# A change to a kernel

A Trainium2 kernel in raw Bass. Each change is traced through the code before it is run; then its result is given, and at the end why.

## The inputs

From the reference program:

~~~python
kernel_name = 'mk_conv_preact_d2_conv_nchw32_f63137'
_drawn_inputs = setup_inputs
def setup_inputs(seed: int = 0):
    np.random.seed(seed)
    _w = jnp.asarray
    def _rec_inputs():
        import jax
        import jax.numpy as jnp
        _gk = jax.random.key(seed)
        x = 7.22e-05 + 1 * jax.random.normal(jax.random.fold_in(_gk, 1), (4, 32, 256, 256), jnp.float32)
        return x
    x = _rec_inputs()
    def _L0_conv_setup():
        import jax, jax.numpy as jnp
        import numpy as np
        PI = np.pi
        EPS_A = 0.0001
        def _frft_1d(x, a):
            a = jnp.clip(a, EPS_A, 2.0 - EPS_A)
            N = x.shape[-1]
            x = jnp.fft.ifftshift(x, axes=-1)
            alpha = a * PI / 2.0
            tan_a2 = jnp.tan(a * PI / 4.0)
            sin_a = jnp.sin(alpha)
            n = jnp.arange(N, dtype=jnp.float32) - N // 2
            c1 = jnp.exp(-1j * PI * n ** 2 * tan_a2 / N)
            c2 = jnp.exp(-1j * PI * n ** 2 / (N * sin_a))
            y = jnp.fft.ifft(jnp.fft.fft(x * c1, axis=-1) * c2, axis=-1)
            y = y * c1 / jnp.sqrt(jnp.abs(sin_a) + 1e-12)
            return jnp.fft.fftshift(y, axes=-1)
        def _frft2d(x, ax, ay):
            y = _frft_1d(x, ay)
            y = jnp.swapaxes(_frft_1d(jnp.swapaxes(y, -1, -2), ax), -1, -2)
            return y
        key = jax.random.key(seed)
        kx, = jax.random.split(key, 1)
        B, C, H, W = (4, 32, 256, 256)
        x = jax.random.normal(kx, (B, C, H, W), dtype=jnp.float32)
        alpha = jnp.float32(0.5)
        w = jnp.zeros((C, 2 * C), dtype=jnp.float32)
        w = w.at[jnp.arange(C), jnp.arange(C)].set(1.0)
        return {'x': x, 'alpha': alpha, 'w': w}
    _L0_conv_all = _L0_conv_setup()
    _L0_conv_in = {k: v for k, v in _L0_conv_all.items() if k in ('alpha', 'w', )}
    del _L0_conv_all
    def _L1_conv_setup():
        import jax, jax.numpy as jnp
        import numpy as np
        key = jax.random.key(seed)
        k1, k2 = jax.random.split(key)
        x = jax.random.normal(k1, (8, 32, 252, 252), dtype=jnp.float32)
        weight = jax.random.normal(k2, (32, 32, 5, 5), dtype=jnp.float32)
        return {'x': x, 'weight': weight}
    _L1_conv_all = _L1_conv_setup()
    _L1_conv_in = {k: v for k, v in _L1_conv_all.items() if k in ('weight', )}
    del _L1_conv_all
    return {
        "x": x,
        "L0_conv_alpha": _L0_conv_in["alpha"],
        "L0_conv_w": _L0_conv_in["w"],
        "L1_conv_weight": _L1_conv_in["weight"],
    }
def setup_inputs(seed=0):
    import zlib
    import numpy as np
    out = dict(_drawn_inputs(seed))
    spreads = {}
    factors = {}
    for name, (base, spread) in spreads.items():
        noise = np.random.default_rng([zlib.crc32(name.encode()), seed]).standard_normal(out[name].shape)
        drawn = base * np.exp(spread * noise) if base else spread * noise
        out[name] = jnp.asarray(drawn.astype(out[name].dtype))
    for name, factor in factors.items():
        out[name] = (out[name] * factor).astype(out[name].dtype)
    return out
~~~

## The kernel

This version passes the check below. Parts that the changes do not touch are left out, as marked.

~~~python
from contextlib import ExitStack
import numpy as np
import concourse.bass as bass
from concourse import mybir
P = 128
F32 = mybir.dt.float32
F16 = mybir.dt.float16
I32 = mybir.dt.int32
ALU = mybir.AluOpType
ACT = mybir.ActivationFunctionType
AX_X = mybir.AxisListType.X
PI = float(np.float32(np.pi))
# ... lines 13 to 23 left out
def frft_conv_kernel(nc, x, alpha, grid_sq, dft_cos, dft_sin, mix_w, conv_w, tap, quad_mean, out, x1_dram):
    B, C, H, W = x.shape
    Q = P // C
    NPAIR = C // 2
    NB = H // P
    EW, OW = W // 2 + 1, W // 2 - 1
    NBLK = H // Q + 1
    NUNIT = NBLK // 2 + 1
    HALF = NUNIT // 2
    ROWS = (HALF * 2 * Q, HALF * 2 * Q + Q)
    RMAX = ROWS[1]
    EXT = H + 4
    WP = W + 4
# ... lines 37 to 41 left out
    CB = 5
    assert P == Q * C and NB == 2 and NBLK == 65 and NUNIT == 33 and NOUT == 2 * HALF
    with ExitStack() as ctx:
# ... lines 45 to 47 left out
        arena = sb("arena", [P, 8 * RMAX * C // 2])
        Zflat = arena[:, :].bitcast(F16).rearrange("p (l n) -> p l n", l=8)
        Z = arena[:, :].bitcast(F16).rearrange("p (t k r c) -> p t k r c", t=2, k=4, c=C)
        dft = arena[:, 0:1024].rearrange("p (s k m) -> p s k m", s=2, k=2)
        kern = arena[:, 1024:3072].rearrange("p (s k n) -> p s k n", s=2, k=2)
        part_tmp = arena[:, 3072:6144].rearrange("p (i n) -> p i n", n=256)
        parts = arena[:, 6144:7680].rearrange("p (j n) -> p j n", j=3)
        g_sum = arena[:, 7680:8192]
        grid = arena[:, 8192:8712].rearrange("p (i n) -> p i n", i=2)
# ... lines 57 to 67 left out
        raw = sb("raw", [P, 2, 2, NB, W])
        fold = sb("fold", [P, 2, 2, 2, NB, P])
        split = sb("split", [P, 4, 2, 2, 2, NB, P], F16)
        res = sb("res", [P, 4, 2, W])
        trf = sb("trf", [P, 4, 2, 2, W])
        odd = sb("odd", [P, 2, 2, 2 * OW])
        sq = sb("sq", [P, 2, 2, 2, W])
        convw_raw = sq[:, :].rearrange("p a b c w -> p (a b c w)")[:, 0:3 * KT * P]\
            .rearrange("p (s k m) -> p s k m", s=3, k=KT)
        mag = sb("mag", [P, 4, 2, W])
# ... lines 78 to 83 stand in the diff
        sc = sb("sc", [P, 16])
        bst1 = sb("bst1", [P, C, 6])
        mv1 = sb("mv1", [P, NPAIR, 2])
        gn1 = sb("gn1", [P, 6, NPAIR])
        bst2 = sb("bst2", [P, NBLK, 6])
        gn2 = sb("gn2", [P, 16])
        wmax = sb("wmax", [P, 3])
        names = """primed consts_in first_in0 first_in1 parts_done gcol_hi gcol_lo gcol_ready setup_p setup_v setup_a setup_mm g_ready mid_in link raw_in0 raw_in1 norm_own norm_done raw_n raw_hi raw_lo
            s1_mm s1_free z_hi zmid_in s2_mm y_free odd_done sq_done sum_done r_done d_done rec_done u_done at_done
            sgn_done ang_done mix_mm x1_done st2_done res_in0 res_in1 res_in2 res_in3 x1_out0 x1_out1 x1_out2 x1_out3
            st_in0 st_in1 st1_done st1_v st1_p st1_a gn2_v gn2_p gn2_a w_in w_ready link1 link2
            xc_in xc_pad xc_n xc_extra xc_dif xc_hi xc_lo cv_mm cv_part cv_free cv_out0 cv_out1""".split()
        S = {n: ctx.enter_context(nc.semaphore(n)) for n in names}
        raw_in = [S["raw_in0"], S["raw_in1"]]
        res_in = [S[f"res_in{i}"] for i in range(4)]
        x1_out = [S[f"x1_out{i}"] for i in range(4)]
        st_in = [S["st_in0"], S["st_in1"]]
        first_in = [S["first_in0"], S["first_in1"]]
        cv_out = [S["cv_out0"], S["cv_out1"]]
# ... lines 103 to 109 left out
        PRIME = {"raw_n": 2, "raw_lo": 2, "s1_free": 4, "y_free": 2, "cv_free": 2, "cv_part": 2, "cv_out0": 64, "cv_out1": 64,
                 "st1_done": 2, "xc_lo": 1, "w_ready": 1, "x1_out0": 16, "x1_out1": 16, "x1_out2": 16, "x1_out3": 16}
        def wait(eng, name, n):
            eng.wait_ge(S[name], n + PRIME.get(name, 0))
# ... lines 114 to 116 left out
        def walk(eng, step, n, start, ahead):
            for u, pair in ((0, Pair(0, 0, 0, 0)), (1, Pair(1, 1, 0, 0)), (2, None)):
                start(u)
                step(u, u, pair)
            with eng.Fori(0, 3) as i:
# ... lines 122 to 127 left out
        class Half:
            def __init__(self, b, h, conv, stats):
                self.b, self.h, self.conv, self.stats = b, h, conv, stats
                self.n = HALF + h
                self.first = b * NUNIT + HALF * h
                self.pairs = (b * 2 + h) * NPAIR
                self.chans = (b * 2 + h) * C
                self.rows = ROWS[h]
            def has(self, v):
# ... lines 137 to 146 stand in the diff
                    return None
                return p
        def batches(eng, half, last_conv):
            def batch(b, conv, stats):
                half(Half(b, 0, conv, stats))
                half(Half(b, 1, conv, stats))
            batch(0, False, True)
            with eng.Fori(1, B - 1) as b:
                batch(b, True, True)
            batch(B - 1, True, False)
            last_conv()
        def after(hf):
            if hf.h == 0:
                return Half(hf.b, 1, hf.conv, hf.stats)
            return Half(hf.b + 1, 0, True, True) if hf.stats else None
        GCOL = ((0, 0, EW), (3 * EW, 1, OW))
        def gcol_part(j):
            base, first, n = GCOL[j]
            part = parts[:, j, :].rearrange("p (i n) -> p i n", i=2)[:, :, first:first + n]
            return (part, *(Gcol[:, t, base + n:base + 3 * n].rearrange("p (i n) -> p i n", i=2) for t in range(2)))
# ... lines 167 to 173 left out
        def _(sp):
            sp.dma_start(grid[:, 0, :], grid_sq).then_inc(S["consts_in"], 16)
            sp.dma_start(sc[:, 0:1], alpha.to_broadcast([P, 1])).then_inc(S["consts_in"], 16)
            sp.dma_start(dft[:, 0, :, :], dft_cos.rearrange("(k p) m -> p k m", p=P)).then_inc(S["consts_in"], 16)
            sp.dma_start(dft[:, 1, :, :], dft_sin.rearrange("(k p) m -> p k m", p=P)).then_inc(S["consts_in"], 16)
            sp.dma_start(mixw[:, :, :], mix_w).then_inc(S["consts_in"], 16)
            sp.dma_start(tapm[:, :, :], tap).then_inc(S["consts_in"], 16)
            sp.dma_start(quadm[:, :], quad_mean).then_inc(S["consts_in"], 16)
            sp.dma_start(convw_raw[:, 0:2], conv_w).then_inc(S["w_in"], 16)
            def load_stats(b, p):
                wait(sp, "st1_done", b * C + 2 * p)
                for k in range(2):
                    sp.dma_start(stat_in[:, k, :], x_stat[bass.ds(b, 1), :, bass.ds(2 * p + k, 1), :]
                                 .rearrange("b p c n -> (b p) (c n)")).then_inc(st_in[k], 16)
            def load_raw(hf, g, k, free=False):
                if not free:
                    wait(sp, "raw_n", hf.pairs + g - 1)
                sp.dma_start(raw[:, k, :, :, :], x_rows[bass.ds(hf.b, 1), :, bass.ds(2 * g, 2), :, :]
                             .rearrange("b p c k w -> (b p) c k w")).then_inc(raw_in[k], 16)
            sp.wait_ge(S["primed"], 1)
            for g in range(C // 4):
                if g >= 2:
                    wait(sp, "st1_done", 4 * (g - 1))
                sp.dma_start(four_channels(g % 2), x_stat[0, :, 4 * g:4 * g + 4, :]).then_inc(first_in[g % 2], 16)
            sp.wait_ge(S["g_ready"], 2)
            sp.wait_ge(S["setup_p"], 1)
            for r, (t, im) in enumerate(((0, 0), (0, 0), (1, 0), (0, 1), (0, 1), (1, 1))):
                first = neg_mid[0:1, t, :] if im else Grow[0:1, t, 1, 0, 1:1 + EW]
                second = Grow[0:1, t, 1, 0 if im else 1, 1:1 + EW]
                sp.dma_start(Gmid[r:r + 1, 0:EW], first).then_inc(S["mid_in"], 16)
                sp.dma_start(Gmid[r:r + 1, EW:2 * EW], second).then_inc(S["mid_in"], 16)
            def load_res(hf, u, s):
                b, h = hf.b, hf.h
                per = 9 if s == 0 else 8
                wait(sp, f"x1_out{s}", b * (16 * per) + 64 * h + 4 * (u - s))
                for q in range(Q):
                    row = 8 * u + (q - 1 + 8 * HALF * h)
                    if isinstance(u, int) and u == 0 and h == 0 and q == 0:
                        rows = x[bass.ds(b, 1), :, 1:4:2, :]
                    elif isinstance(u, int) and u == HALF:
                        r = [H - 1, H - 2, H - 3, 2][q]
                        rows = x[bass.ds(b, 1), :, r:r + 1, :]
                    else:
# ... lines 217 to 225 stand in the diff
                for q in range(Q):
                    sp.dma_start(out[bass.ds(cb, 1), :, bass.ds(16 * c + (4 * k + q), 2, step=8), :]
                                 .rearrange("b c r w -> (b c) r w"), outs[C * q:C * q + C, k, :, :])\
                      .then_inc(cv_out[k], 16)
            def load_weights(cb):
                sp.wait_ge(S["u_done"], (cb + 1) * NUNIT)
                sp.dma_start(convw_raw[:, 0:2], conv_w).then_inc(S["w_in"], 16)
            def start_conv(cb):
                for s in range(4):
                    wait(sp, f"x1_out{s}", (cb + 1) * (16 * (9 if s == 0 else 8)))
                load_chunk(cb, 0)
# ... lines 237 to 242 left out
            def half(hf):
                b = hf.b
                if hf.h == 0 and hf.conv:
                    load_weights(b - 1)
                with sp.Fori(0, NPAIR // 2 - 2) as i:
                    for k in range(2):
                        load_raw(hf, 2 * i + (k + 4), k)
                if hf.h == 0 and hf.conv:
                    start_conv(b - 1)
                load_res(hf, 0, 0)
                sp.wait_ge(S["s1_free"], hf.chans + C + 4)
                for r, (t, ri) in enumerate(((0, 0), (1, 0), (0, 0), (0, 1), (1, 1), (0, 1))):
# ... lines 255 to 261 stand in the diff
                        load_stats(b + 1, u - 3)
                    if hf.has(u - 1) and not (isinstance(u, int) and u == 1):
                        load_res(hf, u - 1, (s + 3) % 4)
                    if hf.has(u - 3):
                        v, t, m = u - 3, (s + 1) % 4, hf.blocks(u - 3)
# ... lines 267 to 287 stand in the diff
            for k in range(4):
                ahead(Half(0, 0, False, True), k)
            batches(sp, half, last)
        @block.gpsimd
        def _(pool):
# ... lines 293 to 298 left out
            for j in range(2):
                part, hi, lo = gcol_part(j)
                ins = nc.gpsimd.tensor_tensor(lo, part, hi, ALU.subtract)
            ins.then_inc(S["gcol_lo"], 1)
            def pair_lo(hf, g, k):
                pool.wait_ge(S["raw_hi"], hf.pairs + g + 1)
                nc.gpsimd.tensor_tensor(split[:, k, 1], fold[:, k % 2], split[:, k, 0], ALU.subtract)\
                    .then_inc(S["raw_lo"], 1)
# ... lines 307 to 322 stand in the diff
                with pool.Fori(0, NPAIR // 4 - 1) as i:
                    for k in range(4):
# ... lines 325 to 330 stand in the diff
                        n = hf.blocks(u)
                        pool.wait_ge(S["sq_done"], hf.first + u + 1)
                        nc.gpsimd.tensor_tensor(sq[:, s % 2, 0, 0:n], sq[:, s % 2, 0, 0:n], sq[:, s % 2, 1, 0:n], ALU.add)\
# ... lines 334 to 337 left out
                        nc.gpsimd.tensor_tensor(ang[:, t, 0:m], trf[:, t, 0:m, 0, :], sq[:, t % 2, 0, 0:m], ALU.mult)\
                            .then_inc(S["u_done"], 1)
                    if hf.has(u):
# ... lines 341 to 356 stand in the diff
        @block.scalar
        def _(act):
            A = nc.scalar
            act.wait_ge(S["setup_v"], 1)
            A.activation(grid[:, 0, :], grid[:, 1, :], ACT.Sin).then_inc(S["setup_a"], 1)
            act.wait_ge(S["setup_v"], 2)
            A.activation(grid[:, 1, :], grid[:, 1, :], ACT.Sin).then_inc(S["setup_a"], 1)
            act.wait_ge(S["parts_done"], 1)
            for j in range(2):
                part, hi, lo = gcol_part(j)
                ins = A.copy(hi, part)
            ins.then_inc(S["gcol_hi"], 1)
            act.wait_ge(S["gcol_lo"], 1)
            for j in range(2):
                _, hi, lo = gcol_part(j)
                for im, to in zip((hi[:, 1, :], lo[:, 1, :]), minus_im(j)):
                    ins = A.activation(to, im, ACT.Copy, scale=-1.0)
            ins.then_inc(S["gcol_ready"], 1)
            def root_of_variance1(b):
                act.wait_ge(S["st1_v"], b * 3 + 3)
                A.activation(gn1[:, 3, :], gn1[:, 1, :], ACT.Sqrt).then_inc(S["st1_a"], 1)
            def root_of_variance2(cb):
                act.wait_ge(S["gn2_v"], cb * 4 + 3)
                A.activation(gn2[:, 5:6], gn2[:, 4:5], ACT.Sqrt).then_inc(S["gn2_a"], 1)
            def pair_hi(hf, g, k):
                wait(act, "raw_n", hf.pairs + g + 1)
                A.copy(split[:, k, 0], fold[:, k % 2]).then_inc(S["raw_hi"], 1)
            def normalise(hf, g, k):
                act.wait_ge(S["link1"], (hf.b + 1) * LINKS1)
# ... lines 386 to 394 stand in the diff
                A.activation(outs[:, k, :, :], psum[:, 5 + 2 * k, :].rearrange("p (j w) -> p j w", j=2),
                             ACT.Identity, bias=gn2[:, 8:9], scale=gn2[:, 9:10]).then_inc(S["cv_part"], 1)
            def ahead(hf, k):
# ... lines 398 to 405 left out
            def half(hf):
                def product_hi(c, s):
                    act.wait_ge(S["s1_mm"], hf.chans + c + 1)
                    A.activation(Z[:, 0, :, 0:hf.rows, bass.ds(c, 1)].rearrange("p k r c -> p k (r c)"),
                                 rows_of(s, hf.rows), ACT.Copy, scale=1.0 / G_SCALE).then_inc(S["z_hi"], 1)
                def pair(g, k):
# ... lines 412 to 414 left out
                    if not isinstance(g, int) or g + AHEAD + 1 < NPAIR:
# ... lines 416 to 418 left out
                turns = 1 if hf.h == 0 and hf.conv else 0
                for k in range(4 * turns):
                    pair(k, k)
                if turns:
                    root_of_variance2(hf.b - 1)
                with act.Fori(turns, NPAIR // 4 - 1) as i:
                    for k in range(4):
                        pair(4 * i + k, k)
                pair(NPAIR - 4, 0)
                if hf.h == 0 and hf.conv:
                    chunk_hi(hf.b - 1, 0, 0)
                for c in range(C - 2 * AHEAD, C):
                    product_hi(c, c % 4)
                def angle(u, s):
                    if hf.has(u - 2):
                        v, t, m = u - 2, (s + 2) % 4, hf.blocks(u - 2)
                        act.wait_ge(S["u_done"], hf.first + v + 1)
                        A.activation(ang[:, t, 0:m], ang[:, t, 0:m], ACT.Arctan).then_inc(S["at_done"], 1)
                        A.activation(trf[:, t, 0:m, 1, :], trf[:, t, 0:m, 1, :], ACT.Sign).then_inc(S["sgn_done"], 1)
                def roots(u, s):
                    if hf.has(u):
                        n = hf.blocks(u)
                        wait(act, "y_free", hf.first + u + 1)
                        A.activation(sq[:, s % 2, 0, 0:n], trf[:, s, 0:n, 0, :], ACT.Square)
                        A.activation(sq[:, s % 2, 1, 0:n], trf[:, s, 0:n, 1, :], ACT.Square).then_inc(S["sq_done"], 1)
                        act.wait_ge(S["sum_done"], hf.first + u + 1)
# ... lines 445 to 450 stand in the diff
                        k = 2 * (s % 2)
                        A.copy(odd[:, s % 2, 0:n, :], psum[:, k:k + n, 2 * EW:512])
                        A.copy(trf[:, s, 0:n, :, 0:EW:EW - 1], psum[:, k:k + n, 0:2 * EW]
# ... lines 454 to 464 stand in the diff
                walk(act, step, hf.n, start, lambda k: ahead(after(hf), k))
            def last():
                root_of_variance2(B - 1)
# ... lines 468 to 477 stand in the diff
            for k in range(4):
                ahead(Half(0, 0, False, True), k)
            batches(act, half, last)
        @block.vector
        def _(dve):
# ... lines 483 to 518 left out
            link(V.tensor_scalar(sc[:, 6:7], acc[:, 0:1], float(W), None, ALU.mult))
# ... lines 520 to 526 left out
            link(V.tensor_scalar(th[:, 0:2], th[:, 0:2], sc[:, 5:6], 1.0 / W, ALU.mult, ALU.mult))
            link(V.tensor_scalar(th[:, 4:260], th[:, 4:260], sc[:, 5:6], 1.0 / W, ALU.mult, ALU.mult))
            link(V.tensor_scalar(th[:, 2:4], th[:, 2:4], sc[:, 7:8], None, ALU.mult))
            link(V.tensor_scalar(kk, th, float(1 / (2 * np.pi)), ROUND, ALU.mult, ALU.add))
            link(V.tensor_scalar(kk, kk, ROUND, None, ALU.subtract))
            for part in (TWO_PI_A, TWO_PI_B, TWO_PI_C):
                link(V.scalar_tensor_tensor(th, kk, -part, th, ALU.mult, ALU.add))
# ... lines 534 to 546 left out
            link(V.tensor_scalar(sc[:, 12:14], cos_[:, 0:2], G_SCALE / W, None, ALU.mult))
            link(V.tensor_scalar(sc[:, 14:16], sin_[:, 0:2], G_SCALE / W, None, ALU.mult))
# ... lines 549 to 557 left out
            for j, (t0, t1, ur, ui, gr, gi) in enumerate(work):
# ... lines 559 to 561 left out
            for j, (t0, t1, ur, ui, gr, gi) in enumerate(work):
                V.scalar_tensor_tensor(ur, psum[:, j, 256:512], sc[:, 14 + j // 2:15 + j // 2], t0, ALU.mult, ALU.add)
                ins = V.scalar_tensor_tensor(ui, psum[:, j, 256:512], sc[:, 12 + j // 2:13 + j // 2], t1,
                                             ALU.mult, ALU.subtract)
# ... lines 566 to 572 left out
            for t0, t1, ur, ui, gr, gi in work:
                V.tensor_tensor(gr, gr, t1, ALU.add)
                ins = V.tensor_tensor(gi, gi, t0, ALU.subtract)
# ... lines 576 to 582 left out
            for j in range(2):
                ins = V.tensor_tensor(Grow[:, 1, j, :, 1:1 + H], rows[j], Grow[:, 0, j, :, 1:1 + H], ALU.subtract)
# ... lines 585 to 591 left out
            def pair_stats(b, p):
                for k in range(2):
                    dve.wait_ge(st_in[k], (b - 1) * (16 * NPAIR) + 16 * p + 16)
                    V.bn_stats(bst1[:, bass.ds(2 * p + k, 1), :].rearrange("p c s -> p (c s)"), stat_in[:, k, :])\
# ... lines 596 to 606 left out
            def mean1(b):
                dve.wait_ge(S["st1_p"], b * 2 + 1)
                link1(V.tensor_copy(gn1[:, 0:2, :], sums1.rearrange("p (g s) -> p s g", s=2)), b, 1)
                link1(V.tensor_tensor(w0, mv1[:, :, 0], mean, ALU.subtract), b, 2)
# ... lines 611 to 632 left out
            def fold_pair(hf, g, k):
                dve.wait_ge(S["link1"], (hf.b + 1) * LINKS1)
                dve.wait_ge(raw_in[k], (hf.pairs + g) * 8 + (16 - 8 * k))
                V.tensor_scalar(raw[:, k, 0], raw[:, k, 0], gn1[:, 4, bass.ds(g, 1)], gn1[:, 5, bass.ds(g, 1)],
                                ALU.mult, ALU.add).then_inc(S["norm_own"], 1)
                wait(dve, "raw_lo", hf.pairs + g - 1)
                for c in range(2):
                    dve.wait_ge(S["norm_done" if c else "norm_own"], hf.pairs + g + 1)
                    a = raw[:, k, c]
                    V.tensor_tensor(fold[:, k, 0, c, :, 1:P], a[:, :, 1:P], a[:, :, W - 1:P:-1], ALU.add)
                    V.tensor_tensor(fold[:, k, 1, c, :, 1:P], a[:, :, 1:P], a[:, :, W - 1:P:-1], ALU.subtract)
                a = raw[:, k].rearrange("p c k w -> p (c k) w")
                e = fold[:, k].rearrange("p f c k w -> p f (c k) w")
                V.tensor_copy(e[:, :, :, 0].rearrange("p f n -> p n f"), a[:, :, 0:P + 1:P]).then_inc(S["raw_n"], 1)
# ... lines 647 to 661 stand in the diff
                    wait(dve, "cv_part", cb * NOUT + 2 * c + (k + 1))
                    V.scalar_tensor_tensor(outs[:, k], psum[:, 6, :].rearrange("p (j w) -> p j w", j=2), gn2[:, 9:10],
                                           outs[:, k], ALU.mult, ALU.add).then_inc(S["cv_free"], 1)
            def spread2(b):
                dve.wait_ge(S["st2_done"], (b + 1) * NBLK)
                link2(V.tensor_copy(bst2[0:C, 0, :], bst2[0:C, NBLK - 1, :]), b, 1)
                V.memset(gn2[:, 4:8], 0.0)
                V.bn_aggr(gn2[:, 0:2], bst2[:, 0:NBLK - 1, :].rearrange("p j s -> p (j s)")).then_inc(S["gn2_v"], 1)
            def mean2(b):
                dve.wait_ge(S["gn2_p"], b * 3 + 1)
                link2(V.tensor_copy(gn2[:, 2:4], sums2[:, 0:2]), b, 2)
                link2(V.tensor_tensor(gn2[:, 6:7], gn2[:, 0:1], gn2[:, 2:3], ALU.subtract), b, 3)
                V.tensor_tensor(gn2[:, 7:8], gn2[:, 6:7], gn2[:, 6:7], ALU.mult).then_inc(S["gn2_v"], 1)
            def var2(b):
                dve.wait_ge(S["gn2_p"], b * 3 + 2)
                dve.wait_ge(S["gn2_v"], b * 4 + 2)
                V.scalar_tensor_tensor(gn2[:, 4:5], sums2[:, 2:3], EPS, gn2[:, 3:4], ALU.add, ALU.add)\
                    .then_inc(S["gn2_v"], 1)
            def scale2(b):
                dve.wait_ge(S["gn2_a"], b + 1)
                dve.wait_ge(S["gn2_v"], b * 4 + 3)
                link2(V.reciprocal(gn2[:, 6:7], gn2[:, 5:6]), b, 4)
                link2(V.tensor_tensor(gn2[:, 6:7], gn2[:, 6:7], gn2[:, 4:5], ALU.mult), b, 5)
                link2(V.tensor_tensor(gn2[:, 6:7], gn2[:, 6:7], gn2[:, 5:6], ALU.add), b, 6)
                link2(V.tensor_scalar(gn2[:, 10:11], gn2[:, 6:7], 0.5, None, ALU.mult), b, 7)
                V.tensor_tensor(wmax[:, 1:2], wmax[:, 0:1], gn2[:, 10:11], ALU.add).then_inc(S["gn2_v"], 1)
                link2(V.reciprocal(gn2[:, 7:8], gn2[:, 10:11]), b, 8)
                link2(V.tensor_scalar(gn2[:, 11:12], gn2[:, 7:8], X_SCALE, None, ALU.mult), b, 9)
                link2(V.scalar_tensor_tensor(gn2[:, 12:13], gn2[:, 2:3], -1.0, gn2[:, 11:12], ALU.mult, ALU.mult), b, 10)
                dve.wait_ge(S["w_in"], (b + 2) * 16)
                V.scalar_tensor_tensor(convw_raw[:, 0:2, 3, :], tapm[:, :, :], gn2[:, 10:11], convw_raw[:, 0:2, 3, :],
                                       ALU.mult, ALU.add).then_inc(S["link2"], 1)
            def factor2(b):
                dve.wait_ge(S["gn2_p"], b * 3 + 3)
                link2(V.tensor_scalar(gn2[:, 13:14].bitcast(I32), sums2[:, 3:4].bitcast(I32), 0x7F800000, None,
                                      ALU.bitwise_and), b, 12)
                V.tensor_copy(gn2[:, 8:9], gn2[:, 2:3])
                V.tensor_scalar(gn2[:, 9:10], gn2[:, 13:14], 1.0 / (W_SCALE * X_SCALE), None, ALU.mult)
                link2(V.reciprocal(gn2[:, 14:15], gn2[:, 13:14]), b, 13)
                link2(V.tensor_tensor(convw_raw[:, 2], convw_raw[:, 0], convw_raw[:, 1], ALU.add), b, 14)
                V.tensor_scalar(gn2[:, 14:15], gn2[:, 14:15], W_SCALE, None, ALU.mult).then_inc(S["link2"], 1)
            def weights(b):
                dve.wait_ge(S["link2"], (b + 1) * LINKS2)
                V.tensor_scalar(convw[:, 0], convw_raw[:, :, :, :], gn2[:, 14:15], None, ALU.mult)\
                    .then_inc(S["w_ready"], 1)
                wait(dve, "w_ready", b * 2 + 1)
                V.scalar_tensor_tensor(convw[:, 1], convw_raw[:, :, :, :], gn2[:, 14:15], convw[:, 0],
                                       ALU.mult, ALU.subtract).then_inc(S["w_ready"], 1)
            def half(hf):
                b = hf.b
                def product_lo(c, s):
                    dve.wait_ge(S["z_hi"], hf.chans + c + 1)
                    V.scalar_tensor_tensor(Z[:, 1, :, 0:hf.rows, bass.ds(c, 1)].rearrange("p k r c -> p k (r c)"),
                                           rows_of(s, hf.rows), 1.0 / G_SCALE,
                                           Z[:, 0, :, 0:hf.rows, bass.ds(c, 1)].rearrange("p k r c -> p k (r c)"),
                                           ALU.mult, ALU.subtract).then_inc(S["s1_free"], 1)
                def pair(g, k):
# ... lines 719 to 721 left out
                parts = {1: mean2, 3: var2, 4: scale2, 5: factor2} if hf.h == 0 and hf.conv else {}
# ... lines 723 to 725 left out
                for g in range(peeled):
                    pair(g, g)
                    if g in parts:
                        parts[g](b - 1)
                with dve.Fori(0, (NPAIR - AHEAD - peeled) // 2) as i:
                    for k in range(2):
                        pair(2 * i + (k + peeled), k + peeled)
                if parts:
                    normalise_x1(b - 1, 0)
                    weights(b - 1)
# ... lines 736 to 741 stand in the diff
                        ev = psum[:, k:k + n, 0:2 * EW].rearrange("p j (i w) -> p j i w", i=2)[:, :, :, 1:EW - 1]
                        od = odd[:, s % 2, 0:n, :].rearrange("p j (i w) -> p j i w", i=2)
                        V.tensor_tensor(trf[:, s, 0:n, :, 1:EW - 1], ev, od, ALU.add)
                        V.tensor_tensor(trf[:, s, 0:n, :, W - 1:EW - 1:-1], ev, od, ALU.subtract).then_inc(S["y_free"], 1)
# ... lines 746 to 750 left out
                    if hf.has(u - 2):
                        v, t, m = u - 2, (s + 2) % 4, hf.blocks(u - 2)
                        dve.wait_ge(S["sgn_done"], hf.first + v + 1)
                        V.scalar_tensor_tensor(ang[:, t, 0:m], ang[:, t, 0:m], float(np.pi / 4), trf[:, t, 0:m, 1, :],
                                               ALU.subtract, ALU.mult).then_inc(S["ang_done"], 1)
                    if hf.has(u - 3):
# ... lines 757 to 759 left out
                        if isinstance(v, int):
# ... lines 761 to 764 left out
                                        res[:, t, 0:m, :], ALU.add).then_inc(S["x1_done"], 1)
                        dve.wait_ge(S["x1_done"], hf.first + v + 1)
                        for e in range(m):
                            V.bn_stats(bst2[:, bass.ds(2 * v + (e + 2 * HALF * hf.h), 1), :].rearrange("p c s -> p (c s)"),
# ... lines 769 to 779 stand in the diff
                walk(dve, step, hf.n, start, lambda k: ahead(after(hf), k))
            def last():
                for part in (spread2, mean2, var2, scale2, factor2):
# ... lines 783 to 792 stand in the diff
        @block.tensor
        def _(pe):
            T = nc.tensor
# ... lines 796 to 809 left out
            def sum2(cb, n):
                pe.wait_ge(S["gn2_v"], cb * 4 + (1, 2, 4)[n])
                to, by, of = ((sums2[:, 0:2], quadm, gn2[:, 0:2]), (sums2[:, 2:3], quadm, gn2[:, 7:8]),
                              (sums2[:, 3:4], ones, wmax[:, 1:2]))[n]
                T.matmul(to, by[:, :], of, start=True, stop=True).then_inc(S["gn2_p"], 1)
            def sum2_read(cb, n):
                name, value = (("link2", cb * LINKS2 + 2), ("gn2_v", cb * 4 + 3), ("link2", cb * LINKS2 + 12))[n]
                pe.wait_ge(S[name], value)
            def conv_part(cb, chunk, k, j):
                wait(pe, "w_ready", cb * 2 + 2)
                wait(pe, "xc_lo", cb * HALF + chunk + 1)
                passes = [(kx, xt, wt) for kx in range(KT) for xt, wt in ((0, 0), (1, 0), (0, 1))]
                cut = len(passes) // 2
                for n, mine in ((0, passes), (1, passes[:cut])) if j == 0 else ((1, passes[cut:]), (2, passes)):
                    if n == 0:
                        wait(pe, "cv_part", cb * NOUT + 2 * chunk - 1)
                    if n == 1 and j == 0:
                        wait(pe, "cv_free", cb * NOUT + 2 * chunk)
                    if n == 2:
                        wait(pe, "cv_part", cb * NOUT + 2 * chunk)
                    blocks = (slice(0, 6, 5), slice(1, 4, 2), slice(2, 5, 2))[n]
                    for kx, xt, wt in mine:
                        ins = T.matmul(psum[:, 5 + n, :], convw[:, wt, (0, 2, 1)[n], kx, :],
                                       conv_in[:, k, xt, blocks, 4 - kx:4 - kx + W],
                                       start=(kx, xt, wt) == passes[0], stop=(kx, xt, wt) == passes[-1])
                    if n != 1 or j == 1:
                        ins.then_inc(S["cv_mm"], 1)
            def half(hf):
                b, R = hf.b, hf.rows
                first_row = ROWS[0] * hf.h
                def channel(c, k, e, sums=None):
                    s = (2 * k + e) % 4
                    wait(pe, "s1_free", hf.chans + c - 3)
                    first = not isinstance(hf.first, int) or hf.first > 0
                    if first and s == 0:
                        wait(pe, "y_free", hf.first)
                    if first and s == 2:
                        pe.wait_ge(S["x1_done"], hf.first)
                    if s >= 2 and hf.conv:
                        wait(pe, "cv_free", (b - 1) * NOUT + HALF * hf.h)
                    if sums is not None:
                        sum2(b - 1, sums)
                    for f in range(2):
                        n = 0
                        if f == 1 and sums is not None:
                            sum2_read(b - 1, sums)
                        for kb in range(NB):
                            for xt, gt in ((0, 0), (0, 1), (1, 0)):
                                ins = T.matmul(psum[:, 2 * s + f, :].rearrange("p (i r) -> p i r", i=2)[:, :, 0:R],
                                               split[:, k, xt, f, e, kb, :],
# ... lines 860 to 863 left out
                def rows_pair(g, k, sums=None):
                    wait(pe, "raw_lo", hf.pairs + g + 1)
                    for e in range(2):
                        channel(2 * g + e, k, e, None if e else sums)
                turns = 2 if hf.h == 0 and hf.conv else 0
                for g in range(4 * turns):
                    rows_pair(g, g % 4, {3: 0, 5: 1, 7: 2}.get(g))
                with pe.Fori(turns, NPAIR // 4) as i:
                    for k in range(4):
                        rows_pair(4 * i + k, k)
                def transform(u, s, n):
                    if isinstance(u, int) and u == 0:
# ... lines 876 to 878 left out
                    wait(pe, "y_free", hf.first + u - 1)
                    for j in range(n):
                        cols = bass.ds((2 * u + j) * P, P)
# ... lines 882 to 893 left out
                def mix(u, s, n):
                    pe.wait_ge(S["ang_done"], hf.first + u + 1)
                    if not isinstance(hf.first + u, int) or hf.first + u > 0:
                        pe.wait_ge(S["x1_done"], hf.first + u)
                    dst = psum[:, 4, 0:256 * n]
                    T.matmul(dst, mixw[:, 0, :], mag[:, s, 0:n].rearrange("p j w -> p (j w)"), start=True, stop=False)
                    T.matmul(dst, mixw[:, 1, :], ang[:, s, 0:n].rearrange("p j w -> p (j w)"),
                             start=False, stop=True).then_inc(S["mix_mm"], 1)
# ... lines 902 to 913 stand in the diff
                walk(pe, step, hf.n, start, lambda k: None)
            def last():
                wait(pe, "cv_free", (B - 1) * NOUT)
                for n in range(3):
                    sum2(B - 1, n)
                with pe.Fori(0, HALF // 2) as i:
                    for k in range(2):
                        for j in range(2):
                            conv_part(B - 1, 2 * i + k, k, j)
# ... lines 923 to 925 left out
def kernel(**inputs):
# ... lines 927 to 930 left out
    B, C, H, W = x.shape
# ... lines 932 to 936 left out
    for q in range(Q):
        for part in range(2):
            mix_w[q * C:(q + 1) * C, part, q * C:(q + 1) * C] = w0[:, part * C:(part + 1) * C].T
# ... lines 940 to 950 left out
    n = np.arange(W)
    pos = np.minimum(n, W - n).astype(np.float64) ** 2
    frq = (n - W // 2).astype(np.float64) ** 2
    grid_sq = np.concatenate([pos.reshape(2, P).T, frq.reshape(2, P).T, np.tile(pos, (P, 1))], axis=1).astype(np.float32)
    turn = 2 * np.pi * (np.outer(n, n) % W) / W
# ... lines 956 to 963 left out
    args.append(nc.dram_tensor("x1_dram", (B, P, H // Q + 1, W), f32, kind="Internal").ap())
# ... lines 965 to 967 left out
~~~

## The check

Each version is built for the chip and then run in the instruction-level simulator with its race detector on. The run must end, and the outputs must be finite and agree with the reference within bounds. A version can fail by a data race, a semaphore race, a deadlock, NaN or inf, wrong values, a read of memory that it has not written, or a refusal by the build. The simulator fills memory that was never written with NaN and refuses most reads of bytes that still belong to an earlier tile. The race detector takes semaphore waits and drains, with what follows from them, as order. Queue order serves between TensorE's matmuls and transposes, except in the row-tile case below; on another engine it does not order a compute instruction's write after an earlier compute instruction's read, whatever the distance. It also counts as data races, when nothing orders them, two engines on one PSUM bank and 32-partition quadrant, reads included; two matmuls from different row tiles of one tiling mode into one bank and quadrant; and two Pool instructions in which different Q7 cores both read or both write the same 16 partitions, the cores being counted from each operand's start partition. A wait on an engine's compute instruction covers its earlier compute instructions. Most reads of SBUF or PSUM bytes last written under another tensor's name are refused, padding included.

## Change 1, to the kernel above

~~~diff
--- before.py
+++ after.py
@@ -78,6 +78,7 @@
         ang = sb("ang", [P, 4, 2, W])
         stat_in = sb("stat_in", [P, 2, 2 * W])
         x1t = sb("x1t", [P, CB + 1, WP])
+        x1t_more = arena[:, 0:(CB + 1) * WP].rearrange("p (j w) -> p j w", j=CB + 1)
         conv_in = sb("conv_in", [P, 2, 2, CB + 1, WP], F16)
         outs = sb("outs", [P, 2, 2, W])
         ang_s = sb("ang_s", [P, 3, 3])
@@ -137,10 +138,16 @@
                 return not isinstance(v, int) or 0 <= v < self.n
             def blocks(self, v):
                 return 1 if isinstance(v, int) and v == HALF else 2
-            def next_chunk(self, pair):
-                if pair is None or not self.conv or pair.j or (self.h and isinstance(pair.c, int) and pair.c == HALF // 2 - 1):
+            def next_chunk(self, pair, j):
+                if pair is None or not self.conv or pair.j != j or (self.h and isinstance(pair.c, int) and pair.c == HALF // 2 - 1):
                     return None
                 return pair.c + (HALF // 2 * self.h + 1)
+            def ended(self, u, pair):
+                if not self.conv:
+                    return None
+                if pair is not None and pair.j == 0 and not (isinstance(u, int) and u == 0):
+                    return pair.c + (HALF // 2 * self.h - 1)
+                return HALF // 2 * self.h + HALF // 2 - 1 if isinstance(u, int) and u == HALF + 2 else None
             def stat(self, u):
                 p = u - 3
                 if not self.stats or self.h or (isinstance(p, int) and not 0 <= p < HALF):
@@ -217,9 +224,9 @@
                         rows = x[bass.ds(b, 1), :, bass.ds(row, 2, step=4), :]
                     sp.dma_start(res[C * q:C * q + C, s, 0:hf.blocks(u), :], rows.rearrange("b c r w -> (b c) r w"))\
                       .then_inc(res_in[s], 16)
-            def load_chunk(cb, e):
-                wait(sp, "xc_lo", cb * HALF + e)
-                sp.dma_start(x1t[:, 0:CB, 1:1 + W], x1_dram[bass.ds(cb, 1), :, bass.ds(4 * e, CB), :]
+            def load_chunk(cb, e, buf=x1t, ring=1):
+                wait(sp, "xc_lo", cb * HALF + e + (1 - ring))
+                sp.dma_start(buf[:, 0:CB, 1:1 + W], x1_dram[bass.ds(cb, 1), :, bass.ds(4 * e, CB), :]
                              .rearrange("b p j w -> (b p) j w")).then_inc(S["xc_in"], 16)
             def store_out(cb, c, k):
                 wait(sp, "cv_free", cb * NOUT + 2 * c + (k + 1))
@@ -255,7 +262,7 @@
                     sp.dma_start(Zmid[r:r + 1, 0:hf.rows * C], Zflat[0:1, 4 * t + 2 + ri, 0:hf.rows * C])\
                       .then_inc(S["zmid_in"], 16)
                 def step(u, s, pair):
-                    e = hf.next_chunk(pair)
+                    e = hf.next_chunk(pair, 0)
                     if e is not None:
                         load_chunk(b - 1, e)
                     if hf.stat(u) is not None:
@@ -267,21 +274,25 @@
                         sp.wait_ge(S["x1_done"], hf.first + v + 1)
                         sp.dma_start(x1_dram[bass.ds(b, 1), :, bass.ds(2 * v + 2 * HALF * hf.h, m), :]
                                      .rearrange("b p j w -> (b p) j w"), res[:, t, 0:m, :]).then_inc(x1_out[t], 16)
-                    if pair is not None and hf.conv and pair.j:
+                    c = hf.ended(u, pair)
+                    if c is not None:
                         for k in range(2):
-                            store_out(b - 1, pair.c + HALF // 2 * hf.h, k)
+                            store_out(b - 1, c, k)
                     if isinstance(u, int) and u == 2 and after(hf):
                         pre(after(hf))
                 walk(sp, step, hf.n, lambda k: None, lambda k: ahead(after(hf), k))
             def last():
                 load_weights(B - 1)
                 start_conv(B - 1)
-                with sp.Fori(0, HALF - 1) as i:
-                    load_chunk(B - 1, i + 1)
+                load_chunk(B - 1, 1, x1t_more, 2)
+                with sp.Fori(0, HALF // 2 - 1) as i:
+                    for e, buf in enumerate((x1t, x1t_more)):
+                        load_chunk(B - 1, 2 * i + (e + 2), buf, 2)
+                        for k in range(2):
+                            store_out(B - 1, 2 * i + e, k)
+                for e in (HALF - 2, HALF - 1):
                     for k in range(2):
-                        store_out(B - 1, i, k)
-                for k in range(2):
-                    store_out(B - 1, HALF - 1, k)
+                        store_out(B - 1, e, k)
                 for k in range(2):
                     wait(sp, f"cv_out{k}", B * HALF * 64)
             pre(Half(0, 0, False, True))
@@ -307,16 +318,17 @@
             def ahead(hf, k):
                 if hf and k < 2:
                     pair_lo(hf, k, k)
-            def chunk_lo(cb, e, k):
+            def chunk_differences(cb, e, buf=x1t):
                 pool.wait_ge(S["xc_n"], cb * HALF + e + 1)
-                nc.gpsimd.tensor_tensor(x1t[:, 5, :], x1t[:, 2, :], x1t[:, 3, :], ALU.subtract)\
+                nc.gpsimd.tensor_tensor(buf[:, 5, :], buf[:, 2, :], buf[:, 3, :], ALU.subtract)\
                     .then_inc(S["xc_extra"], 1)
-                nc.gpsimd.tensor_tensor(x1t[:, 0, :], x1t[:, 0, :], x1t[:, 1, :], ALU.subtract)
+                nc.gpsimd.tensor_tensor(buf[:, 0, :], buf[:, 0, :], buf[:, 1, :], ALU.subtract)
                 pool.wait_ge(S["xc_extra"], cb * HALF + e + 1)
-                nc.gpsimd.tensor_tensor(x1t[:, 2:5:2, :], x1t[:, 2:5:2, :], x1t[:, 1:4:2, :], ALU.subtract)\
+                nc.gpsimd.tensor_tensor(buf[:, 2:5:2, :], buf[:, 2:5:2, :], buf[:, 1:4:2, :], ALU.subtract)\
                     .then_inc(S["xc_dif"], 1)
+            def chunk_lo(cb, e, k, buf=x1t):
                 pool.wait_ge(S["xc_hi"], cb * HALF + e + 1)
-                nc.gpsimd.tensor_tensor(conv_in[:, k, 1], x1t[:, :, :], conv_in[:, k, 0], ALU.subtract)\
+                nc.gpsimd.tensor_tensor(conv_in[:, k, 1], buf[:, :, :], conv_in[:, k, 0], ALU.subtract)\
                     .then_inc(S["xc_lo"], 1)
             def half(hf):
                 pair_lo(hf, 2, 2)
@@ -325,6 +337,7 @@
                         pair_lo(hf, 4 * i + (k + AHEAD), (k + AHEAD) % 4)
                 pair_lo(hf, NPAIR - 1, 3)
                 if hf.h == 0 and hf.conv:
+                    chunk_differences(hf.b - 1, 0)
                     chunk_lo(hf.b - 1, 0, 0)
                 def step(u, s, pair):
                     if hf.has(u):
@@ -341,16 +354,23 @@
                         pool.wait_ge(S["r_done"], hf.first + u + 1)
                         nc.gpsimd.tensor_tensor(sq[:, s % 2, 0, 0:n], sq[:, s % 2, 1, 0:n], mag[:, s, 0:n], ALU.add)\
                             .then_inc(S["d_done"], 1)
-                    e = hf.next_chunk(pair)
+                    e = hf.next_chunk(pair, 0)
+                    if e is not None:
+                        chunk_differences(hf.b - 1, e)
+                    e = hf.next_chunk(pair, 1)
                     if e is not None:
                         chunk_lo(hf.b - 1, e, 1 - pair.k)
                 walk(pool, step, hf.n, lambda k: None, lambda k: ahead(after(hf), k))
             def last():
+                chunk_differences(B - 1, 0)
                 chunk_lo(B - 1, 0, 0)
+                chunk_differences(B - 1, 1, x1t_more)
                 with pool.Fori(0, HALF // 2 - 1) as i:
-                    chunk_lo(B - 1, 2 * i + 1, 1)
-                    chunk_lo(B - 1, 2 * i + 2, 0)
-                chunk_lo(B - 1, HALF - 1, 1)
+                    chunk_lo(B - 1, 2 * i + 1, 1, x1t_more)
+                    chunk_differences(B - 1, 2 * i + 2, x1t)
+                    chunk_lo(B - 1, 2 * i + 2, 0, x1t)
+                    chunk_differences(B - 1, 2 * i + 3, x1t_more)
+                chunk_lo(B - 1, HALF - 1, 1, x1t_more)
             for k in range(4):
                 ahead(Half(0, 0, False, True), k)
             batches(pool, half, last)
@@ -386,9 +406,9 @@
                 act.wait_ge(raw_in[k], (hf.pairs + g) * 8 + (16 - 8 * k))
                 A.activation(raw[:, k, 1], raw[:, k, 1], ACT.Identity, bias=gn1[:, 5, bass.ds(g, 1)],
                              scale=gn1[:, 4, bass.ds(g, 1)]).then_inc(S["norm_done"], 1)
-            def chunk_hi(cb, e, k):
+            def chunk_hi(cb, e, k, buf=x1t):
                 act.wait_ge(S["xc_dif"], cb * HALF + e + 1)
-                A.copy(conv_in[:, k, 0], x1t[:, :, :]).then_inc(S["xc_hi"], 1)
+                A.copy(conv_in[:, k, 0], buf[:, :, :]).then_inc(S["xc_hi"], 1)
             def rows_out(cb, c, k):
                 act.wait_ge(S["cv_mm"], cb * (3 * HALF) + 3 * c + (2 * k + 1))
                 wait(act, f"cv_out{k}", cb * (HALF * 64) + c * 64)
@@ -445,6 +465,12 @@
                         A.activation(mag[:, s, 0:n], sq[:, s % 2, 0, 0:n], ACT.Sqrt, bias=tiny[:, 0:1])
                         A.activation(sq[:, s % 2, 1, 0:n], trf[:, s, 0:n, 1, :], ACT.Abs).then_inc(S["r_done"], 1)
                 def step(u, s, pair):
+                    c = hf.ended(u, pair)
+                    if c is not None:
+                        rows_out(hf.b - 1, c, 1)
+                    e = hf.next_chunk(pair, 1)
+                    if e is not None:
+                        chunk_hi(hf.b - 1, e, 1 - pair.k)
                     if hf.has(u):
                         n = hf.blocks(u)
                         act.wait_ge(S["s2_mm"], hf.first + u + 1)
@@ -454,11 +480,8 @@
                                .rearrange("p j (i w) -> p j i w", i=2)[:, :, :, 0:EW:EW - 1]).then_inc(S["odd_done"], 1)
                     angle(u, s)
                     roots(u, s)
-                    e = hf.next_chunk(pair)
-                    if e is not None:
-                        chunk_hi(hf.b - 1, e, 1 - pair.k)
-                    if pair is not None and hf.conv:
-                        rows_out(hf.b - 1, pair.c + HALF // 2 * hf.h, pair.j)
+                    if pair is not None and hf.conv and pair.j:
+                        rows_out(hf.b - 1, pair.c + HALF // 2 * hf.h, 0)
                 def start(k):
                     if k == 2 and hf.h == 1 and hf.stats:
                         root_of_variance1(hf.b + 1)
@@ -468,10 +491,10 @@
                 chunk_hi(B - 1, 0, 0)
                 with act.Fori(0, HALF // 2 - 1) as i:
                     for k in range(2):
-                        chunk_hi(B - 1, 2 * i + (k + 1), 1 - k)
+                        chunk_hi(B - 1, 2 * i + (k + 1), 1 - k, (x1t_more, x1t)[k])
                         for e in range(2):
                             rows_out(B - 1, 2 * i + k, e)
-                chunk_hi(B - 1, HALF - 1, 1)
+                chunk_hi(B - 1, HALF - 1, 1, x1t_more)
                 for k in range(4):
                     rows_out(B - 1, HALF - 2 + k // 2, k % 2)
             root_of_variance1(0)
@@ -647,15 +670,15 @@
             def ahead(hf, k):
                 if hf and k in (0, 1, 3):
                     fold_pair(hf, k - k // 3, (0, 1, None, 0)[k])
-            def normalise_x1(cb, e):
+            def normalise_x1(cb, e, buf=x1t):
                 dve.wait_ge(S["xc_in"], (cb * HALF + e + 1) * 16)
-                V.tensor_scalar(x1t[:, 0:CB, 1:1 + W], x1t[:, 0:CB, 1:1 + W], gn2[:, 11:12], gn2[:, 12:13],
+                V.tensor_scalar(buf[:, 0:CB, 1:1 + W], buf[:, 0:CB, 1:1 + W], gn2[:, 11:12], gn2[:, 12:13],
                                 ALU.mult, ALU.add).then_inc(S["xc_pad"], 1)
                 dve.wait_ge(S["xc_pad"], cb * HALF + e + 1)
-                V.tensor_copy(x1t[:, 0:CB, 0:1], x1t[:, 0:CB, 2:3])
-                V.tensor_copy(x1t[:, 0:CB, W + 1:W + 2], x1t[:, 0:CB, W - 1:W])
-                V.tensor_copy(x1t[:, 0:CB, W + 2:W + 3], x1t[:, 0:CB, W - 2:W - 1])
-                V.tensor_copy(x1t[:, 0:CB, W + 3:W + 4], x1t[:, 0:CB, 3:4]).then_inc(S["xc_n"], 1)
+                V.tensor_copy(buf[:, 0:CB, 0:1], buf[:, 0:CB, 2:3])
+                V.tensor_copy(buf[:, 0:CB, W + 1:W + 2], buf[:, 0:CB, W - 1:W])
+                V.tensor_copy(buf[:, 0:CB, W + 2:W + 3], buf[:, 0:CB, W - 2:W - 1])
+                V.tensor_copy(buf[:, 0:CB, W + 3:W + 4], buf[:, 0:CB, 3:4]).then_inc(S["xc_n"], 1)
             def add_middle(cb, c):
                 dve.wait_ge(S["cv_mm"], cb * (3 * HALF) + 3 * c + 2)
                 for k in range(2):
@@ -736,6 +759,9 @@
                 for c in range(C - 2 * AHEAD, C):
                     product_lo(c, c % 4)
                 def step(u, s, pair):
+                    c = hf.ended(u, pair)
+                    if c is not None:
+                        add_middle(b - 1, c)
                     if hf.has(u):
                         n, k = hf.blocks(u), 2 * (s % 2)
                         dve.wait_ge(S["odd_done"], hf.first + u + 1)
@@ -769,11 +795,9 @@
                                        res[:, t, e, :]).then_inc(S["st2_done"], 1)
                     if hf.stat(u) is not None:
                         pair_stats(b + 1, u - 3)
-                    e = hf.next_chunk(pair)
+                    e = hf.next_chunk(pair, 0)
                     if e is not None:
                         normalise_x1(b - 1, e)
-                    if pair is not None and hf.conv and pair.j:
-                        add_middle(b - 1, pair.c + HALF // 2 * hf.h)
                 def start(k):
                     if hf.h == 1 and hf.stats:
                         (spread1, mean1, scale1)[k](b + 1)
@@ -783,10 +807,13 @@
                     part(B - 1)
                 normalise_x1(B - 1, 0)
                 weights(B - 1)
-                with dve.Fori(0, HALF - 1) as c:
-                    normalise_x1(B - 1, c + 1)
+                normalise_x1(B - 1, 1, x1t_more)
+                with dve.Fori(0, HALF // 2 - 1) as i:
+                    for e, buf in enumerate((x1t, x1t_more)):
+                        normalise_x1(B - 1, 2 * i + (e + 2), buf)
+                        add_middle(B - 1, 2 * i + e)
+                for c in (HALF - 2, HALF - 1):
                     add_middle(B - 1, c)
-                add_middle(B - 1, HALF - 1)
             for k in range(4):
                 ahead(Half(0, 0, False, True), k)
             batches(dve, half, last)
@@ -902,12 +929,18 @@
                 def step(u, s, pair):
                     if isinstance(u, int) and u == 0:
                         wait(pe, "s1_free", hf.chans + C)
-                    if pair is not None and hf.conv:
-                        conv_part(b - 1, pair.c + HALF // 2 * hf.h, pair.k, pair.j)
+                    def part():
+                        if pair is not None and hf.conv:
+                            conv_part(b - 1, pair.c + HALF // 2 * hf.h, pair.k, pair.j)
+                    early = isinstance(u, int) and u == 0
+                    if early:
+                        part()
                     if hf.has(u):
                         transform(u, s, hf.blocks(u))
                     if hf.has(u - 3):
                         mix(u - 3, (s + 1) % 4, hf.blocks(u - 3))
+                    if not early:
+                        part()
                 def start(k):
                     if k and hf.h == 1 and hf.stats:
                         sum1(b + 1, k - 1)
~~~

### Trace

1. Hunks in order.
- `x1t_more`: a float32 view of `arena[:, 0:1560]`, shape [P, 6, 260].
- `next_chunk(pair, j)` and new `ended(u, pair)`: select which step preloads a chunk and which finishes one.
- SP: `load_chunk` gains `buf` and `ring`. `step` stores at `ended`. `last` loads alternately into `x1t` and `x1t_more`. Semaphores: `xc_lo`, `xc_in`, `cv_free`, `cv_out`.
- Pool: `chunk_lo` is split into `chunk_differences` (`xc_n`, `xc_extra`, `xc_dif`) and `chunk_lo` (`xc_hi`, `xc_lo`).
- ACT: `chunk_hi` moves to the j=1 step. `rows_out(...,1)` moves to `ended`, and `rows_out(...,0)` to j=1. Banks 5 and 7.
- DVE: `normalise_x1` takes a buffer. `add_middle` moves to `ended`. Bank 6.
- PE: `conv_part` follows transform and mix except at u=0.

2. Does the loop body in a middle batch still make progress? Take chunk c, with j=0 at step u and j=1 at u+1. PE at u runs the transform, the mix and `conv_part(c,0)`. The opening `rows_out(c-1,1)` on ACT waits for `cv_mm` 3(c-1)+3, and PE produced that at the preceding part. The opening `add_middle(c-1)` on DVE waits for 3(c-1)+2 and for `cv_part` 2(c-1)+2, which that `rows_out` gives. `conv_part(c,0)` waits for `cv_part` 2c-1 and `cv_free` 2c, both supplied at the start of this step. At u+1, n=2 waits for `cv_part` 2c, already met. No cycle appears.

3. Does the preload chain close? SP at j=0 loads e=c+1 after `xc_lo` for chunk c. DVE normalises at the end of that step, and Pool runs `chunk_differences(e)` there. At j=1, ACT runs `chunk_hi(e)` after `xc_dif`, then Pool runs `chunk_lo(e)` after `xc_hi`. `conv_part(c+1,0)` comes later. The chain has one `x1t` load outstanding at a time, because each load waits until the previous chunk's `xc_lo` has arrived.

4. Could `chunk_hi(e)` overwrite `conv_in[:, 1-pair.k]` while PE reads chunk c-1 there? ACT has already run `rows_out(c-1,1)` at the j=0 step. Its `act.wait_ge(S["cv_mm"], ... 3*c + (2*k+1))` covers every matmul of chunk c-1. Pool's low half waits for `xc_hi`, which follows. This overwrite is ordered.

5. Are output stores matched? `rows_out(c,0)` at j=1 needs c completed stores of 64 after the prime. `store_out(c-1,0)` was issued at j=0 and waits for `cv_free` 2c-1, given by the opening `add_middle`. `rows_out(c-1,1)` needs `store_out(c-2,1)`, issued a chunk before. For the end of a half, `ended` returns chunk 7 or 15 at u=18, the final chunk of that half. The body of `walk` is partly left out, but the printed start gives c=0 at u=0 and u=1 and None at u=2. In half 1, PE channels with s>=2 wait for `cv_free` (b-1)*32+16, which is exactly eight chunks of two. The bank 5 to 7 reads are therefore finished before those writes. The placement of `sums1` is not printed.

6. Is `arena` free for `x1t_more` in `last`? Before the first load into it, `start_conv(B-1)` waits on all four `x1_out` semaphores for B batches. Each store follows `x1_done`, which follows the mix, which follows the unit's transform matmuls reading Z. The final unit is included, so Z is dead. The bytes remain under the name `arena`, and 1560 floats fit. Rows 0..4 are written by the DMA in columns 1..256 and by the four DVE copies in columns 0, 257, 258 and 259. Row 5 is written whole by Pool before ACT reads it. There is no unwritten read.

7. Does buffer reuse in `last` hold? Loading e=2 into `x1t` waits for `xc_lo` cb*16+2-1, meaning chunk 0's low half is done. e=3 into `x1t_more` waits for chunk 1's. ACT at k=0 reads `x1t_more` for e=1 and at k=1 `x1t` for e=2, while Pool uses 1 with `x1t_more` and 2 with `x1t`. At i=6, SP loads 14 and 15; DVE normalises 14 and 15 and adds 12 and 13, then 14 and 15. Counts finish at 16. The buffers agree, and `normalise_x1(2)` before `add_middle(0)` needs only chunk 0's low half, so nothing blocks.

8. Can two loads in flight satisfy one wait on `xc_in`? Let B=4, cb=3, HALF=16. `start_conv(3)` runs `load_chunk(3, 0)`, waiting for `xc_lo` 48 (+1 prime). The next line, `load_chunk(B - 1, 1, x1t_more, 2)`, waits for 48+1+(1-2)=48 (+1), the same value. SP therefore issues both DMAs one after the other, with no wait on the first one's completion. Both carry `.then_inc(S["xc_in"], 16)`.

9. What does DVE require? `normalise_x1(3, 0)` has `dve.wait_ge(S["xc_in"], (48 + 0 + 1) * 16)`, that is 784. The semaphore stands at 768 after three batches. The Trainium skill, in "DMA: Bandwidth & Descriptors", says up to 16 engines finish independently, each posting its own increment, and that two DMAs in flight on one semaphore can reach a threshold before the earlier transfer has landed. Eight increments of chunk 0 and eight of chunk 1 give 784 while part of `x1t` is still old.

10. Does anything on another path order it? The DVE work before this (`spread2` to `factor2`) waits on `st2_done`, `gn2_*`, `w_in` and `link2`, none on chunk 0's load. SP has no wait for `xc_in`, `xc_pad` or `xc_n`. Same queue is not completion order for DMAs. Nothing closes this.

11. Does it recur? The load of e=2 waits only for chunk 0's `xc_lo`. Chunk 1's load can still be outstanding then, so the wait at 800 can be met by increments of loads 1 and 2. Before the change, `xc_lo` of chunk e-1 implied its load had landed. The other rotating inputs (`raw_in`, `st_in`, `res_in`, `first_in`) have one semaphore per slot; `xc_in` is still a single semaphore after its ring went to two.

12. Weighing: the middle batches trace clean, and `last` is sound in buffers, values and counts, with no deadlock. The unordered increments on `xc_in` follow from program structure on every schedule: the 784 wait can be met by a mixture of two DMAs' increments. The consequent read of `x1t` could also be named a data race, but the ambiguous wait comes first. The forecast is a semaphore race on `xc_in` in the last batch's convolution.

Verdict before the run: it fails with a semaphore race (chance of passing: 7 in 100).

### Result

The version failed with a semaphore race.

~~~text
SemaphoreRace: DVE (I-11785) waits for semaphore $162 xc_in >= 784, which can be met by SP (I-3520) (incremented it to 784) and also by SP (I-3522) (incremented it to 800): on hardware the wait may pass after either.
~~~

## Trying a fix

Steps 8 and 9 found it: 784 is `normalise_x1(3, 0)`'s wait, and the SP increments to 784 and 800 belong to chunks 0 and 1. A repair must order each load after the previous load's arrival; a wait in `load_chunk` also covers step 11.

~~~diff
--- before.py
+++ after.py
@@ -227,4 +227,5 @@
             def load_chunk(cb, e, buf=x1t, ring=1):
                 wait(sp, "xc_lo", cb * HALF + e + (1 - ring))
+                sp.wait_ge(S["xc_in"], (cb * HALF + e) * 16)
                 sp.dma_start(buf[:, 0:CB, 1:1 + W], x1_dram[bass.ds(cb, 1), :, bass.ds(4 * e, CB), :]
                              .rearrange("b p j w -> (b p) j w")).then_inc(S["xc_in"], 16)
~~~

Load e now starts after all 16 increments of load e-1, so an uncounted increment follows the counted ones and DVE's wait is unambiguous. Both buffers and the load ahead of the consuming chunk remain. The new wait needs only a DMA already issued by SP, so it adds no cycle; in middle batches `xc_lo` already implies it. The counts stay 16 per load. A second, hidden fault in the moved steps is the main risk. Chance of passing: 90 in 100.

The patched version passed the check.

The pass confirms that `xc_in` is no longer ambiguous; the patched version was not run on a chip. The wait cures the fault but orders more than needed: two loads of `last` can no longer be in flight together, though both buffers stay. "A repair must order each load after the previous load's arrival" is false: a semaphore per buffer, as in `raw_in`, would also do.

## Why change 1 failed

An increment that a wait for at least a count leaves out is safe if it is ordered after the wait or after the increments counted; otherwise it races if the wait can also be met by it in place of a counted one, as here. The skill page "DMA: Bandwidth & Descriptors" gives the hardware side: stale partitions were seen on trn2, so a chip could normalise old bytes of `x1t`. Before the change, each load waited for the previous chunk's `xc_lo`, so one semaphore sufficed.

The trace in hindsight. The forecast was right. Steps 8 to 10 decided it: equal `xc_lo` thresholds, the wait that two loads could meet, and no other path ordering the first load. Recounted, these hold. Step 2 has one small slip that leaves its conclusion standing: of the two counts that it names for `conv_part(c,0)`, only `cv_free` 2c comes at the start of this step, from the opening `add_middle(c-1)`. `cv_part` 2c-1 comes from `rows_out(c-1,0)`, at the end of the preceding j=1 step. Step 5 leaned on a partly left-out `walk` and on the unprinted place of `sums1`. The recurrence in step 11 is the same fault, and the patched version lacks it, since the new wait stands in `load_chunk` itself. That version's pass settles, for the simulator, the `arena` reuse and the moved convolution steps.

To carry over. When a load ring gains a buffer, recount how many DMAs can be in flight on each completion semaphore. One cure is a semaphore per buffer with its own count of loads; another is to make each load wait until the one before it has landed, or until the wait on that one has passed, which gives up their overlap.
